# A change to a kernel

A Trainium2 kernel in Tile for eight cores. Each change is traced through the code before it is run; then its result is given, and at the end why.

## The inputs

From the reference program:

~~~python
kernel_name = 'mk_xattn_ffn_d1_seqx_r2_a7e938'
~~~

The reference program's inputs, by name, type and shape, before any split over the cores:

~~~text
x: bfloat16 [8, 1024, 512]
ctx_1024: bfloat16 [8, 64, 512]
L0_xattn_Wq: bfloat16 [512, 512]
L0_xattn_bq: bfloat16 [512]
L0_xattn_Wk: bfloat16 [512, 512]
L0_xattn_bk: bfloat16 [512]
L0_xattn_Wv: bfloat16 [512, 512]
L0_xattn_bv: bfloat16 [512]
L0_xattn_Wo: bfloat16 [512, 512]
L0_xattn_bo: bfloat16 [512]
L0_ffn_w_freq_real: bfloat16 [512, 512]
L0_ffn_w_freq_imag: bfloat16 [512, 512]
L0_ffn_bias: bfloat16 [512]
~~~

## The kernel

This version passes the check below.

~~~python
import ml_dtypes
import numpy as np
from concourse import bass, mybir
from concourse.libnrt import ArmIdentity, get_fabric
BF = mybir.dt.bfloat16
F32 = mybir.dt.float32
ET = mybir.EngineType
AF = mybir.ActivationFunctionType
OP = mybir.AluOpType
ALL = ("core_a", "core_b", "hbm")
D = 512
ISQ = 1.0 / float(np.sqrt(32.0))
PE_COL = 1.0 / 1950
DVE_BIAS = 0.3
XN_ENG = {"DVE": 0.33}
def input_shard_spec():
    return {"x": (ALL, None, None), "ctx_1024": (ALL, None, None)}
def rank0_of(arm):
    base = arm.logical - arm.logical % 8
    for k in range(128):
        a = ArmIdentity(k, n=128)
        if a.logical == base:
            return a.pa
def dft_tables():
    n = np.arange(D)
    ang = 2.0 * np.pi * (np.outer(n, n) % D) / D
    c, s = np.cos(ang), np.sin(ang)
    c1, s1 = c.copy(), s.copy()
    c1[0], s1[0] = 0.0, 0.0
    f1 = np.zeros((8, 128, 4, 192))
    for r in range(8):
        rows = np.array([t * 128 + 16 * r + i for t in range(4) for i in range(16)])
        blk = np.concatenate([c1[:, rows], s1[:, rows], -c1[:, rows]], axis=1)
        f1[r] = blk.reshape(4, 128, 192).transpose(1, 0, 2)
    f2 = np.concatenate([c[:, 0:257], s[:, 1:256]], axis=1).reshape(4, 128, D).transpose(1, 0, 2) / D
    return f1.astype(ml_dtypes.bfloat16), f2.astype(ml_dtypes.bfloat16)
class Op:
    def __init__(self, name, engs, fn, deps=(), prio=0.0, ready=0.0, alloc=None, uses=()):
        self.name, self.engs, self.fn, self.prio, self.ready = name, engs, fn, prio, ready
        self.deps, self.alloc, self.uses = list(deps), alloc, list(uses)
def list_schedule(ops, bufs, lat=0.2, window=0.15):
    by = {o.name: o for o in ops}
    users = {}
    for o in ops:
        for k in o.uses:
            users.setdefault(k, []).append(o.name)
    free, done, on, owner, order = {}, {}, {}, {p: [] for p in bufs}, []
    left = list(ops)
    while left:
        cands = []
        for o in left:
            if any(d not in done for d in o.deps):
                continue
            t_res = 0.0
            if o.alloc:
                pool, key = o.alloc
                if len(owner[pool]) >= bufs[pool]:
                    old = users[owner[pool][-bufs[pool]]]
                    if any(u not in done for u in old):
                        continue
                    t_res = max(done[u] for u in old) + lat
            for e, cost in o.engs.items():
                t = max([free.get(e, 0.0), o.ready, t_res] + [done[d] + (lat if on[d] != e else 0.0) for d in o.deps])
                bias = DVE_BIAS if len(o.engs) > 1 and e == "DVE" else 0.0
                cands.append((t, t + cost, o.prio, t + cost + bias, o, e))
        assert cands, [o.name for o in left]
        best = {}
        for c in cands:
            o = c[4]
            if o.name not in best or c[3] < best[o.name][3]:
                best[o.name] = c
        cands = list(best.values())
        t0 = min(c[0] for c in cands)
        e0 = min((c for c in cands if c[0] == t0), key=lambda c: c[2])[5]
        t, end, _, _, o, e = min((c for c in cands if c[5] == e0 and c[0] <= t0 + window), key=lambda c: (c[2], c[0]))
        free[e], done[o.name], on[o.name] = end, end, e
        if o.alloc:
            owner[o.alloc[0]].append(o.alloc[1])
        order.append((o, e, t))
        left.remove(o)
    return order
def kernel(tc, ins, outs):
    nc = tc.nc
    out = outs[0]
    x = ins["x"]
    ctx = ins["ctx_1024"]
    fab = get_fabric()
    f1_np, f2_np = dft_tables()
    ident_d = nc.inline_tensor(np.eye(128).astype(ml_dtypes.bfloat16), name="ident_c")
    f1_d = nc.inline_tensor(f1_np.reshape(8, 128, 768), name="f1_c")
    f2_d = nc.inline_tensor(f2_np.reshape(128, 2048), name="f2_c")
    pid = nc.sync.partition_id()
    with (
        tc.sbuf_pool(name="const", bufs=1) as cp,
        tc.sbuf_pool(name="work", bufs=4) as wp,
        tc.psum_pool(name="psm", bufs=6) as psm,
        tc.psum_pool(name="psa", bufs=1) as psa,
    ):
        ident = cp.tile([128, 128], BF, name="ident")
        wn = {k: [cp.tile([128, 2, D], BF, name=f"n{k}{h}") for h in range(2)] for k in ("Wq", "Wk", "Wv", "Wo")}
        ctxn = cp.tile([64, D], BF, name="ctxn")
        xp = [cp.tile([128, 1, D], BF, name=f"x{j}") for j in range(2)]
        xp += [cp.tile([128, 2, D], BF, name=f"xp{c}") for c in range(1, 4)]
        xt = [xp[0][:, 0, :], xp[1][:, 0, :]] + [xp[2 + c][:, u, :] for c in range(3) for u in range(2)]
        wr = cp.tile([128, 4, D], BF, name="wr")
        wi = cp.tile([128, 4, D], BF, name="wi")
        f1 = cp.tile([128, 4, 192], BF, name="f1")
        f2 = cp.tile([128, 4, D], BF, name="f2")
        brow = {k: cp.tile([1, D], BF, name="b" + k) for k in ("bq", "bk", "bv")}
        bbc = {k: cp.tile([128, D], BF, name="b" + k) for k in ("bo", "fb")}
        def wload(eng, k, h):
            eng.dma_start(out=wn[k][h][:], in_=ins["L0_xattn_" + k][h * 256:(h + 1) * 256, :].rearrange("(c p) i -> p c i", p=128))
        def fload(eng, t, name):
            eng.dma_start(out=t[:], in_=ins[name][:, :].rearrange("(c p) i -> p c i", p=128))
        def xload(eng, i):
            n = 1 if i < 2 else 2
            j = i if i < 2 else 2 * (i - 1)
            eng.dma_start(out=xp[i][:], in_=x[0, j * 128:(j + n) * 128, :].rearrange("(c p) i -> p c i", p=128))
        def row(nm):
            return ins[nm][:].rearrange("(a n) -> a n", a=1)
        xload(nc.scalar, 0)
        nc.sync.dma_start(out=ident[:], in_=ident_d[:, :])
        wload(nc.sync, "Wq", 0)
        xload(nc.scalar, 1)
        wload(nc.sync, "Wq", 1)
        for k in ("bq", "bk", "bv"):
            nc.gpsimd.dma_start(out=brow[k][:], in_=row("L0_xattn_" + k))
        nc.sync.dma_start(out=ctxn[:], in_=ctx[0, :, :])
        wload(nc.sync, "Wk", 0)
        wload(nc.sync, "Wk", 1)
        xload(nc.sync, 2)
        wload(nc.sync, "Wv", 0)
        wload(nc.sync, "Wv", 1)
        nc.gpsimd.dma_start(out=bbc["bo"][:], in_=row("L0_xattn_bo").to_broadcast([128, D]))
        nc.gpsimd.dma_start(out=bbc["fb"][:], in_=row("L0_ffn_bias").to_broadcast([128, D]))
        nc.sync.dma_start(out=f1[:].rearrange("p a b -> p (a b)"),
                          in_=f1_d[bass.ds(pid, 1), :, :].rearrange("a p f -> p (a f)"))
        fload(nc.sync, wr, "L0_ffn_w_freq_real")
        fload(nc.sync, wi, "L0_ffn_w_freq_imag")
        xload(nc.sync, 3)
        nc.sync.dma_start(out=f2[:].rearrange("p a b -> p (a b)"), in_=f2_d[:, :])
        wload(nc.sync, "Wo", 0)
        wload(nc.sync, "Wo", 1)
        xload(nc.sync, 4)
        nc.scalar.preload_act_table_set("natural_log_exp_and_others")
        eps = cp.tile([128, 1], F32, name="eps")
        nc.gpsimd.memset(eps[:], 1e-5)
        ones = cp.tile([1, 128], BF, name="ones")
        nc.gpsimd.memset(ones[:], 1.0)
        warm = cp.tile([128, D], BF, name="warm")
        nc.vector.memset(warm[:], 0.0)
        kbd = cp.tile([128, 4, 2, 128], BF, name="kbd")
        nc.vector.memset(kbd[:], 0.0)
        vbd = cp.tile([128, 8, 66], BF, name="vbd")
        nc.vector.memset(vbd[:], 0.0)
        nc.vector.memset(vbd[0:64, :, 32:33], 1.0)
        nc.vector.memset(vbd[64:128, :, 65:66], 1.0)
        Mall = cp.tile([128, 4, D], BF, name="Mall")
        mine = cp.tile([64, D], BF, name="mine")
        stage = [cp.tile([128, D], BF, name=f"st{j}") for j in range(8)]
        land = cp.tile([128, 7, 8, D], BF, name="land")
        xb = [cp.tile([128, D], BF, name=f"xb{j}") for j in range(8)]
        wT = {k: cp.tile([128, 4, D], BF, name="t" + k) for k in wn}
        ctxT = cp.tile([128, 4, 2, 64], BF, name="ctxT")
        bqc = cp.tile([128, 4], F32, name="bqc")
        AT = cp.tile([128, 4, 128], BF, name="AT")
        ps, sb = {}, {}
        ops = []
        def new(pool, key, shape, dt):
            if pool == "psa":
                ps[key] = psa.tile(shape, dt, name="psa_t")
                return ps[key]
            n = int(np.prod(shape[1:]))
            ap = psm.tile([128, D], F32, name="psm_t")[:]
            if dt == BF:
                ap = ap.bitcast(BF)
            ap = ap[0:shape[0], 0:n]
            if len(shape) == 3:
                ap = ap.rearrange("p (a b) -> p a b", a=shape[1])
            ps[key] = ap
            return ap
        def add(name, engs, cost, fn, deps=(), prio=0.0, ready=0.0, alloc=None, uses=()):
            if isinstance(engs, str):
                engs = {engs: cost}
            if alloc:
                alloc = (alloc, name)
                uses = [name] + list(uses)
            ops.append(Op(name, engs, fn, deps, prio, ready, alloc, uses))
        def move(e, o, i):
            if e == "DVE":
                nc.vector.tensor_copy(o, i)
            else:
                nc.scalar.copy(o, i)
        EVB = {"DVE": 0.34, "ACT": 0.48}
        def transpose_op(name, rows, dst, deps, prio, ready=0.0, cols=128):
            def pe(e):
                t = new("psm", name, [128, 4, cols], BF)
                for i, r in enumerate(rows()):
                    nc.tensor.transpose(t[:, i, :], r, ident[0:cols, 0:cols])
            add(name, "PE", cols * 4 * PE_COL, pe, deps, prio, ready, alloc="psm")
            add(name + "e", EVB, 0, lambda e: move(e, dst(), ps[name][:]), [name], prio, uses=[name])
        def warm_pe(e):
            t = new("psm", "warm", [128, D], F32)
            for _ in range(8):
                nc.tensor.matmul(t[:], lhsT=warm[:, 0:128], rhs=warm[:], start=True, stop=True)
        add("warm", "PE", 3.4, warm_pe, [], -20, 0.4, alloc="psm")
        def weight(k, ready, prio):
            for o in range(4):
                transpose_op(f"w{k}{o}",
                             lambda o=o: [wn[k][o // 2][:, o % 2, i * 128:(i + 1) * 128] for i in range(4)],
                             lambda o=o: wT[k][:, :, o * 128:(o + 1) * 128], [], prio + 0.1 * o, ready[o // 2])
        weight("Wq", (3.6, 4.8), -10)
        weight("Wk", (6.2, 7.1), -8)
        weight("Wv", (7.4, 8.1), 4)
        weight("Wo", (15.3, 16.0), 11)
        def ctx_pe(e):
            t = new("psm", "ctx", [128, 4, 64], BF)
            for i in range(4):
                nc.tensor.transpose(t[:, i, :], ctxn[:, i * 128:(i + 1) * 128], ident[0:64, 0:64])
        add("ctx", "PE", 256 * PE_COL, ctx_pe, [], -8.4, 6.0, alloc="psm")
        add("ctxe0", {"DVE": .3, "ACT": .35}, 0, lambda e: move(e, ctxT[:, :, 0, :], ps["ctx"][:]), ["ctx"], -9, uses=["ctx"])
        add("ctxe1", {"DVE": .3, "ACT": .35}, 0, lambda e: move(e, ctxT[:, :, 1, :], ps["ctx"][:]), ["ctx"], -9, uses=["ctx"])
        def bq_pe(e):
            t = new("psm", "bq", [128, 4], F32)
            for i in range(4):
                nc.tensor.matmul(t[:, i:i + 1], lhsT=brow["bq"][:, i * 128:(i + 1) * 128], rhs=ones[:, 0:1],
                                 start=True, stop=True)
        add("bq", "PE", 0.1, bq_pe, [], -8.4, 6.0, alloc="psm")
        add("bqe", "DVE", 0.1, lambda e: nc.vector.tensor_copy(bqc[:], ps["bq"][:]), ["bq"], -9, uses=["bq"])
        def k_pe(e):
            t = new("psm", "k", [128, 4, 64], F32)
            for o in range(4):
                for i in range(4):
                    nc.tensor.matmul(t[:, o, :], lhsT=wT["Wk"][:, i, o * 128:(o + 1) * 128], rhs=ctxT[:, i, 0, :],
                                     start=(i == 0), stop=False)
                nc.tensor.matmul(t[:, o, :], lhsT=brow["bk"][:, o * 128:(o + 1) * 128], rhs=ones[:, 0:64],
                                 start=False, stop=True)
        def k_evac(hs):
            def fn(e):
                for h in hs:
                    dst = kbd[32 * h:32 * h + 32, :, h // 2, (h % 2) * 64:(h % 2) * 64 + 64]
                    src = ps["k"][32 * h:32 * h + 32, :, :]
                    if e == "ACT":
                        nc.scalar.mul(dst, src, ISQ)
                    else:
                        nc.vector.tensor_scalar(dst, src, ISQ, None, OP.mult)
            return fn
        add("k", "PE", 1280 * PE_COL, k_pe, ["ctxe0"] + [f"wWk{o}e" for o in range(4)], -7, alloc="psm")
        add("ke0", "DVE", 0.7, k_evac((0, 2)), ["k"], -7, uses=["k"])
        add("ke1", "ACT", 0.75, k_evac((1, 3)), ["k"], -7, uses=["k"])
        def v_pe(e):
            t = new("psm", "v", [128, D], F32)
            for i in range(4):
                nc.tensor.matmul(t[:], lhsT=ctxT[:, i, :, :].rearrange("p a k -> p (a k)"), rhs=wT["Wv"][:, i, :],
                                 start=(i == 0), stop=False)
            nc.tensor.matmul(t[:], lhsT=ones[:], rhs=brow["bv"][:], start=False, stop=True)
        def v_src(h):
            return ps["v"][64 * h:64 * h + 64].rearrange("p (u a d) -> p u a d", u=8, a=2)[:, :, h, :]
        add("v", "PE", 2560 * PE_COL, v_pe, ["ctxe0", "ctxe1"] + [f"wWv{o}e" for o in range(4)], 5, alloc="psm")
        add("ve0", EVB, 0, lambda e: move(e, vbd[0:64, :, 0:32], v_src(0)), ["v"], 5, uses=["v"])
        add("ve1", EVB, 0, lambda e: move(e, vbd[64:128, :, 33:65], v_src(1)), ["v"], 5, uses=["v"])
        def spec1(k):
            def fn(e):
                if k == 0:
                    new("psm", "A0", [128, 4, 128], F32)
                for d in range(4):
                    nc.tensor.matmul(ps["A0"][:, k, :], lhsT=wr[:, d, k * 128:(k + 1) * 128], rhs=f1[:, d, 0:128],
                                     start=(d == 0), stop=False)
                for d in range(4):
                    nc.tensor.matmul(ps["A0"][:, k, :], lhsT=wi[:, d, k * 128:(k + 1) * 128], rhs=f1[:, d, 64:192],
                                     start=False, stop=(d == 3))
            return fn
        for k in range(4):
            add(f"A{k}", "PE", 1024 * PE_COL, spec1(k), [f"A{k - 1}"] if k else [], 6 + .1 * k, 12.4,
                alloc=None if k else "psm", uses=[] if not k else ["A0"])
        add("Ae", {"DVE": .6, "ACT": .48}, 0, lambda e: move(e, AT[:], ps["A0"][:]), ["A3"], 6, uses=["A0"])
        def spec2(e):
            t = new("psm", "M", [64, D], F32)
            for a, (lo, hi) in enumerate(((0, 257), (257, 512))):
                for k in range(4):
                    nc.tensor.matmul(t[:, lo:hi], lhsT=AT[:, k, a * 64:(a + 1) * 64], rhs=f2[:, k, lo:hi],
                                     start=(k == 0), stop=(k == 3))
        qs = cp.tile([64, 256], F32, name="qs")
        def spec_e(e):
            p = ps["M"]
            nc.vector.tensor_copy(qs[:, 0:255], p[:, 257:512])
            nc.vector.tensor_copy(mine[:, 0:257:256], p[:, 0:257:256])
            nc.vector.tensor_tensor(mine[:, 1:256], p[:, 1:256], qs[:, 0:255], OP.add)
            nc.vector.tensor_tensor(mine[:, 511:256:-1], p[:, 1:256], qs[:, 0:255], OP.subtract)
        def bcast(e):
            with tc.collective(replica_groups=[list(range(8))], shared_outs=[Mall[:]], sems=1) as cc:
                inc = cc.remote_dma_broadcast_einops(Mall[:], mine[:], remote_sem=cc.sems[0],
                                                     repeat="R (t i) c -> S (R i) t c",
                                                     sizes={"t": 4, "i": 16})
                cc.wait_inc(cc.sems[0], inc, acquire=[Mall[:]])
        add("M", "PE", 2048 * PE_COL, spec2, ["Ae"], 6, 14.6, alloc="psm")
        add("Me", "DVE", 1.4, spec_e, ["M"], 6, uses=["M"])
        add("Mall", "CC", 3.0, bcast, ["Me"], 6)
        XREADY = (2.6, 3.9, 7.7, 7.7, 13.2, 13.2, 16.8, 16.8)
        T = 4.7
        CH = [(0, 2), (2, 2), (4, 2), (6, 1), (7, 1)]
        chunk_of = {j0 + u: (c, u) for c, (j0, n) in enumerate(CH) for u in range(n)}
        def st1(e, c, u, j):
            st = wp.tile([128, 6], F32, name="st")
            nc.vector.bn_stats(st[:], xt[j])
            nc.vector.bn_aggr(sb["mv", c][:, u, :], st[:])
        def rs1(e, c):
            rs = sb["rs", c]
            nc.scalar.activation(rs[:], sb["mv", c][:, :, 1:2], AF.Ln, bias=eps[:])
            nc.scalar.activation(rs[:], rs[:], AF.Exp, scale=-0.5)
        def xn(e, c, u, j):
            sb["xn", j] = wp.tile([128, D], BF, name="xn")
            eng = nc.vector if e == "DVE" else nc.gpsimd
            eng.tensor_scalar(sb["xn", j][:], xt[j], sb["mv", c][:, u, 0:1], sb["rs", c][:, u, :],
                              OP.subtract, OP.mult)
        def xb_f(e, j):
            nc.gpsimd.tensor_tensor(xb[j][:], xt[j], bbc["bo"][:], OP.add)
        def q_pe(e, c, n, h):
            t = new("psm", f"q{c}{h}", [128, 2, n], F32)
            for a in range(2):
                o = 2 * h + a
                for i in range(4):
                    nc.tensor.matmul(t[:, a, :], lhsT=wT["Wq"][:, i, o * 128:(o + 1) * 128],
                                     rhs=sb["xT", c][:, i, :], start=(i == 0), stop=(i == 3))
        def q_ev(e, c, n, h):
            t, d = ps[f"q{c}{h}"], sb["qT", c][:, 2 * h:2 * h + 2, :]
            if e == "DVE":
                nc.vector.tensor_tensor(d, t, bqc[:, 2 * h:2 * h + 2].unsqueeze(2).to_broadcast([128, 2, n]), OP.add)
            else:
                for a in range(2):
                    nc.scalar.activation(d[:, a, :], t[:, a, :], AF.Identity, bias=bqc[:, 2 * h + a:2 * h + a + 1])
        def s_pe(e, c, n, o, w):
            t = new("psm", f"s{c}{o}", [128, 2 * w, n], F32)
            for a in range(2 * w):
                nc.tensor.matmul(t[:, a, :], lhsT=kbd[:, o + a // 2, a % 2, :], rhs=sb["qT", c][:, o + a // 2, :],
                                 start=True, stop=True)
        def s_ex(e, c, o, w):
            nc.scalar.activation(sb["ex", c][:, 2 * o:2 * o + 2 * w, :], ps[f"s{c}{o}"], AF.Exp)
        for c, (j0, nt) in enumerate(CH):
            b, n = j0 * T, nt * 128
            bl, bq_ = (-7, -7.6) if c == 0 else (b, b)
            sb["mv", c] = cp.tile([128, nt, 2], F32, name=f"mv{c}")
            sb["rs", c] = cp.tile([128, nt, 1], F32, name=f"rs{c}")
            sb["xT", c] = cp.tile([128, 4, n], BF, name=f"xT{c}")
            sb["qT", c] = cp.tile([128, 4, n], BF, name=f"qT{c}")
            sb["ex", c] = cp.tile([128, 8, n], BF, name=f"ex{c}")
            for u in range(nt):
                j = j0 + u
                add(f"st{j}", "DVE", 0.7, lambda e, c=c, u=u, j=j: st1(e, c, u, j), [], bl - 3, XREADY[j])
                add(f"xn{j}", XN_ENG, 0, lambda e, c=c, u=u, j=j: xn(e, c, u, j), [f"rs{c}"], bl - 2.5)
                add(f"xb{j}", "POOL", 1.35, lambda e, j=j: xb_f(e, j), [], b + 8, max(XREADY[j], 9.0))
                transpose_op(f"xT{j}",
                             lambda j=j: [sb["xn", j][:, i * 128:(i + 1) * 128] for i in range(4)],
                             lambda c=c, u=u: sb["xT", c][:, :, u * 128:u * 128 + 128], [f"xn{j}"], bl - 1.5)
            add(f"rs{c}", "ACT", 0.43, lambda e, c=c: rs1(e, c), [f"st{j0 + u}" for u in range(nt)], bl - 3)
            for h in range(2):
                add(f"q{c}{h}", "PE", 8 * n * PE_COL, lambda e, c=c, n=n, h=h: q_pe(e, c, n, h),
                    [f"xT{j0 + u}e" for u in range(nt)] + [f"wWq{o}e" for o in range(4)], bq_ + h, alloc="psm")
                add(f"qe{c}{h}", {"DVE": .06 + .27 * nt, "ACT": .4 + .16 * nt}, 0,
                    lambda e, c=c, n=n, h=h: q_ev(e, c, n, h), [f"q{c}{h}", "bqe"], bq_ + h, uses=[f"q{c}{h}"])
            w = 2 // nt
            for o in range(0, 4, w):
                add(f"s{c}{o}", "PE", 2 * w * n * PE_COL, lambda e, c=c, n=n, o=o, w=w: s_pe(e, c, n, o, w),
                    [f"qe{c}{o // 2}", "ke0", "ke1"], b + 1 + o * .5, alloc="psm")
                add(f"ex{c}{o}", "ACT", 0.48, lambda e, c=c, o=o, w=w: s_ex(e, c, o, w),
                    [f"s{c}{o}"], b + 1 + o * .5, uses=[f"s{c}{o}"])
        def av(e, j):
            t = new("psa", f"av{j}", [128, 2, 512], F32)
            c, o = chunk_of[j][0], chunk_of[j][1] * 128
            for u in range(8):
                nc.tensor.matmul(t[:, u // 4, (u % 4) * 66:(u % 4) * 66 + 66], lhsT=sb["ex", c][:, u, o:o + 128],
                                 rhs=vbd[:, u, :], start=True, stop=True)
        def norm(e, j):
            pv = ps[f"av{j}"][:, :, 0:264].rearrange("p a (h e) -> p a h e", e=33)
            rc = wp.tile([128, 2, 8, 1], F32, name="rc")
            nc.vector.reciprocal(rc[:], pv[:, :, :, 32:33])
            at = sb["at", j] = wp.tile([128, D], BF, name="at")
            nc.vector.tensor_tensor(at[:].rearrange("p (a h e) -> p a h e", a=2, h=8), pv[:, :, :, 0:32],
                                    rc[:].to_broadcast([128, 2, 8, 32]), OP.mult)
        def wo(e, j):
            t = new("psm", f"wo{j}", [128, D], F32)
            for i in range(4):
                nc.tensor.matmul(t[:], lhsT=sb["aT", j][:, i, :], rhs=wT["Wo"][:, i, :], start=(i == 0), stop=(i == 3))
        def resid(e, j):
            sb["x1", j] = wp.tile([128, D], BF, name="x1")
            nc.vector.tensor_tensor(sb["x1", j][:], ps[f"wo{j}"][:], xb[j][:], OP.add)
        def st2(e, j):
            st = wp.tile([128, 6], F32, name="st")
            mv = sb["mv2", j] = wp.tile([128, 2], F32, name="mv2")
            nc.vector.bn_stats(st[:], sb["x1", j][:])
            nc.vector.bn_aggr(mv[:], st[:])
        def x1b(e, j):
            sb["x1b", j] = wp.tile([128, D], BF, name="x1b")
            nc.vector.tensor_tensor(sb["x1b", j][:], sb["x1", j][:], bbc["fb"][:], OP.add)
        def rs2(e, j):
            rs = sb["rs2", j] = wp.tile([128, 1], F32, name="rs2")
            nc.scalar.activation(rs[:], sb["mv2", j][:, 1:2], AF.Ln, bias=eps[:])
            nc.scalar.activation(rs[:], rs[:], AF.Exp, scale=-0.5)
        def tr_dst(nm, j):
            sb[nm, j] = wp.tile([128, 4, 128], BF, name=nm)
            return sb[nm, j][:]
        def parts(j):
            return [(0, 512)] if j < 7 else [(0, 256), (256, 512)]
        def ffn(e, j, lo, hi):
            t = new("psm", f"f{j}{lo}", [128, D], F32)
            for i in range(4):
                nc.tensor.matmul(t[:, lo:hi], lhsT=sb["x1T", j][:, i, :], rhs=Mall[:, i, lo:hi], start=(i == 0), stop=(i == 3))
        def final(e, j, lo, hi):
            nc.vector.scalar_tensor_tensor(stage[j][:, lo:hi], ps[f"f{j}{lo}"][:, lo:hi], sb["rs2", j][:],
                                           sb["x1b", j][:, lo:hi], OP.mult, OP.add)
        for j in range(8):
            b, c = j * T + 4, chunk_of[j][0]
            add(f"av{j}", "PE", 528 * PE_COL, lambda e, j=j: av(e, j), ["ve0", "ve1"] + [f"ex{c}{o}" for o in range(0, 4, 2 // CH[c][1])],
                b, alloc="psa")
            add(f"nm{j}", "DVE", 0.8, lambda e, j=j: norm(e, j), [f"av{j}"], b, uses=[f"av{j}"])
            transpose_op(f"aT{j}", lambda j=j: [sb["at", j][:, i * 128:(i + 1) * 128] for i in range(4)],
                         lambda j=j: tr_dst("aT", j), [f"nm{j}"], b + 1)
            add(f"wo{j}", "PE", 2048 * PE_COL, lambda e, j=j: wo(e, j), [f"aT{j}e"] + [f"wWo{o}e" for o in range(4)],
                b + 2, alloc="psm")
            add(f"re{j}", "DVE", 0.62, lambda e, j=j: resid(e, j), [f"wo{j}", f"xb{j}"], b + 2, uses=[f"wo{j}"])
            add(f"sb{j}", "DVE", 0.7, lambda e, j=j: st2(e, j), [f"re{j}"], b + 3)
            add(f"rb{j}", "ACT", 0.35, lambda e, j=j: rs2(e, j), [f"sb{j}"], b + 3)
            add(f"xc{j}", "DVE", 0.34, lambda e, j=j: x1b(e, j), [f"re{j}"], b + 3.5)
            transpose_op(f"x1T{j}", lambda j=j: [sb["x1", j][:, i * 128:(i + 1) * 128] for i in range(4)],
                         lambda j=j: tr_dst("x1T", j), [f"re{j}"], b + 3)
            for lo, hi in parts(j):
                add(f"f{j}{lo}", "PE", 4 * (hi - lo) * PE_COL, lambda e, j=j, lo=lo, hi=hi: ffn(e, j, lo, hi),
                    [f"x1T{j}e", "Mall"], b + 4, alloc="psm")
                add(f"fi{j}{lo}", "DVE", 0.1 + 0.56 * (hi - lo) / 512, lambda e, j=j, lo=lo, hi=hi: final(e, j, lo, hi),
                    [f"f{j}{lo}", f"rb{j}", f"xc{j}"], b + 4, uses=[f"f{j}{lo}"])
        order = list_schedule(ops, {"psm": 6, "psa": 1})
        with tc.manual_schedule(engines={ET.PE, ET.DVE, ET.Activation}):
            for o, e, t in order:
                o.fn(e)
        pieces = [(j, lo, hi) for j in range(8) for lo, hi in parts(j)]
        with tc.collective(replica_groups=[list(range(8))], shared_outs=[land[:]], sems=len(pieces)) as cc:
            sems = cc.sems
            for arm in tc.SwitchCoreId(engines=[ET.Pool], n=128):
                r = arm.logical % 8
                d = rank0_of(arm)
                if r != 0:
                    m = fab.get_dma_mask(arm.pa.rid, int(arm.pa.se_id), d.rid, int(d.se_id))
                    for n, (j, lo, hi) in enumerate(pieces):
                        cc.remote_dma(land[:, r - 1, j, lo:hi], stage[j][:, lo:hi], remote_sem=sems[n],
                                      pid=d.pnc, routing_id=d.rid, dma_engine_mask=m)
                else:
                    cc.wait_entry_barrier(synchronizes=[land[:]])
                    for n, (j, lo, hi) in enumerate(pieces):
                        cc.wait_inc(sems[n], 80, acquire=[land[:, :, j, lo:hi]])
        for arm in tc.SwitchCoreId(engines=[ET.SP], n=128):
            if arm.logical % 8 == 0:
                for j, lo, hi in pieces:
                    nc.sync.dma_start(out=out[0, j * 128:(j + 1) * 128, lo:hi], in_=stage[j][:, lo:hi])
                    nc.sync.dma_start(out=out[1:8, j * 128:(j + 1) * 128, lo:hi].rearrange("b p d -> p b d"),
                                      in_=land[:, :, j, lo:hi])
~~~

## The check

Each version is built for the chip and then run in the instruction-level simulator with its race detector on. The run must end, and the outputs must be finite and agree with the reference within bounds. A version can fail by a data race, a semaphore race, a deadlock, NaN or inf, wrong values, a read of memory that it has not written, or a refusal by the build. The simulator fills memory that was never written with NaN and refuses most reads of bytes that still belong to an earlier tile. Tile gives a tile its slot at its first write; tiles of one tag take their slots in the order in which the code first writes them, while other ready work may be reordered; a deadlock over slots is found when the kernel is built.

## Change 1, to the kernel above

~~~diff
--- before.py
+++ after.py
@@ -7,14 +7,14 @@
 ET = mybir.EngineType
 AF = mybir.ActivationFunctionType
 OP = mybir.AluOpType
-ALL = ("core_a", "core_b", "hbm")
 D = 512
 ISQ = 1.0 / float(np.sqrt(32.0))
 PE_COL = 1.0 / 1950
 DVE_BIAS = 0.3
+R_LO, R_HI = 1e-30, 1e20
 XN_ENG = {"DVE": 0.33}
 def input_shard_spec():
-    return {"x": (ALL, None, None), "ctx_1024": (ALL, None, None)}
+    return {}
 def rank0_of(arm):
     base = arm.logical - arm.logical % 8
     for k in range(128):
@@ -89,10 +89,11 @@
     ident_d = nc.inline_tensor(np.eye(128).astype(ml_dtypes.bfloat16), name="ident_c")
     f1_d = nc.inline_tensor(f1_np.reshape(8, 128, 768), name="f1_c")
     f2_d = nc.inline_tensor(f2_np.reshape(128, 2048), name="f2_c")
-    pid = nc.sync.partition_id()
+    pid = nc.partition_id([ET.SP])
     with (
         tc.sbuf_pool(name="const", bufs=1) as cp,
         tc.sbuf_pool(name="work", bufs=4) as wp,
+        tc.sbuf_pool(name="slow", bufs=1) as zp,
         tc.psum_pool(name="psm", bufs=6) as psm,
         tc.psum_pool(name="psa", bufs=1) as psa,
     ):
@@ -115,17 +116,17 @@
         def xload(eng, i):
             n = 1 if i < 2 else 2
             j = i if i < 2 else 2 * (i - 1)
-            eng.dma_start(out=xp[i][:], in_=x[0, j * 128:(j + n) * 128, :].rearrange("(c p) i -> p c i", p=128))
+            eng.dma_start(out=xp[i][:], in_=x[bass.ds(pid, 1), j * 128:(j + n) * 128, :].rearrange("a (c p) i -> p (a c) i", p=128))
         def row(nm):
             return ins[nm][:].rearrange("(a n) -> a n", a=1)
-        xload(nc.scalar, 0)
-        nc.sync.dma_start(out=ident[:], in_=ident_d[:, :])
-        wload(nc.sync, "Wq", 0)
-        xload(nc.scalar, 1)
-        wload(nc.sync, "Wq", 1)
+        nc.scalar.dma_start(out=ident[:], in_=ident_d[:, :])
+        wload(nc.scalar, "Wq", 0)
+        wload(nc.scalar, "Wq", 1)
+        xload(nc.sync, 0)
+        xload(nc.sync, 1)
         for k in ("bq", "bk", "bv"):
             nc.gpsimd.dma_start(out=brow[k][:], in_=row("L0_xattn_" + k))
-        nc.sync.dma_start(out=ctxn[:], in_=ctx[0, :, :])
+        nc.sync.dma_start(out=ctxn[:], in_=ctx[bass.ds(pid, 1), :, :].rearrange("a k d -> k (a d)"))
         wload(nc.sync, "Wk", 0)
         wload(nc.sync, "Wk", 1)
         xload(nc.sync, 2)
@@ -370,13 +371,20 @@
             for u in range(8):
                 nc.tensor.matmul(t[:, u // 4, (u % 4) * 66:(u % 4) * 66 + 66], lhsT=sb["ex", c][:, u, o:o + 128],
                                  rhs=vbd[:, u, :], start=True, stop=True)
+        rcs = cp.tile([128, 8, 2, 8], F32, name="rcs")
+        okl = cp.tile([128, 128], F32, name="okl")
+        okh = cp.tile([128, 128], F32, name="okh")
+        nok = cp.tile([128, 1], F32, name="nok")
+        bad = cp.tile([128, 1], F32, name="bad")
+        landb = cp.tile([128, 8], F32, name="landb")
+        nc.gpsimd.memset(landb[:], 0.0)
         def norm(e, j):
             pv = ps[f"av{j}"][:, :, 0:264].rearrange("p a (h e) -> p a h e", e=33)
-            rc = wp.tile([128, 2, 8, 1], F32, name="rc")
-            nc.vector.reciprocal(rc[:], pv[:, :, :, 32:33])
+            rc = rcs[:, j, :, :].unsqueeze(3)
+            nc.vector.reciprocal(rc, pv[:, :, :, 32:33])
             at = sb["at", j] = wp.tile([128, D], BF, name="at")
             nc.vector.tensor_tensor(at[:].rearrange("p (a h e) -> p a h e", a=2, h=8), pv[:, :, :, 0:32],
-                                    rc[:].to_broadcast([128, 2, 8, 32]), OP.mult)
+                                    rc.to_broadcast([128, 2, 8, 32]), OP.mult)
         def wo(e, j):
             t = new("psm", f"wo{j}", [128, D], F32)
             for i in range(4):
@@ -428,12 +436,20 @@
                     [f"x1T{j}e", "Mall"], b + 4, alloc="psm")
                 add(f"fi{j}{lo}", "DVE", 0.1 + 0.56 * (hi - lo) / 512, lambda e, j=j, lo=lo, hi=hi: final(e, j, lo, hi),
                     [f"f{j}{lo}", f"rb{j}", f"xc{j}"], b + 4, uses=[f"f{j}{lo}"])
+        def guard(e):
+            rv = rcs[:].rearrange("p j a h -> p (j a h)")
+            nc.vector.tensor_scalar(okl[:], rv, R_LO, None, OP.is_ge)
+            nc.vector.scalar_tensor_tensor(okh[:], rv, R_HI, okl[:], OP.is_le, OP.mult)
+            nc.vector.tensor_reduce(nok[:], okh[:], mybir.AxisListType.X, OP.add)
+            nc.vector.tensor_scalar(bad[:], nok[:], -1.0, 128.0, OP.mult, OP.add)
+            nc.vector.tensor_copy(landb[:, 7:8], bad[:])
+        add("guard", "DVE", 0.7, guard, ["nm7"], 7 * T + 7.2)
         order = list_schedule(ops, {"psm": 6, "psa": 1})
         with tc.manual_schedule(engines={ET.PE, ET.DVE, ET.Activation}):
             for o, e, t in order:
                 o.fn(e)
         pieces = [(j, lo, hi) for j in range(8) for lo, hi in parts(j)]
-        with tc.collective(replica_groups=[list(range(8))], shared_outs=[land[:]], sems=len(pieces)) as cc:
+        with tc.collective(replica_groups=[list(range(8))], shared_outs=[land[:], landb[:]], sems=len(pieces) + 1) as cc:
             sems = cc.sems
             for arm in tc.SwitchCoreId(engines=[ET.Pool], n=128):
                 r = arm.logical % 8
@@ -441,11 +457,16 @@
                 if r != 0:
                     m = fab.get_dma_mask(arm.pa.rid, int(arm.pa.se_id), d.rid, int(d.se_id))
                     for n, (j, lo, hi) in enumerate(pieces):
+                        if n == 7:
+                            cc.remote_dma(landb[:, r - 1:r], bad[:], remote_sem=sems[-1],
+                                          pid=d.pnc, routing_id=d.rid, dma_engine_mask=m)
                         cc.remote_dma(land[:, r - 1, j, lo:hi], stage[j][:, lo:hi], remote_sem=sems[n],
                                       pid=d.pnc, routing_id=d.rid, dma_engine_mask=m)
                 else:
-                    cc.wait_entry_barrier(synchronizes=[land[:]])
+                    cc.wait_entry_barrier(synchronizes=[land[:], landb[:]])
                     for n, (j, lo, hi) in enumerate(pieces):
+                        if n == 7:
+                            cc.wait_inc(sems[-1], 80, acquire=[landb[:, 0:7]])
                         cc.wait_inc(sems[n], 80, acquire=[land[:, :, j, lo:hi]])
         for arm in tc.SwitchCoreId(engines=[ET.SP], n=128):
             if arm.logical % 8 == 0:
@@ -453,3 +474,74 @@
                     nc.sync.dma_start(out=out[0, j * 128:(j + 1) * 128, lo:hi], in_=stage[j][:, lo:hi])
                     nc.sync.dma_start(out=out[1:8, j * 128:(j + 1) * 128, lo:hi].rearrange("b p d -> p b d"),
                                       in_=land[:, :, j, lo:hi])
+        badb = cp.tile([128, 8], BF, name="badb")
+        onec = cp.tile([128, 1], BF, name="onec")
+        nc.gpsimd.memset(onec[:], 1.0)
+        nc.vector.tensor_copy(badb[:], landb[:])
+        pf = psm.tile([128, D], F32, name="psm_t")
+        nc.tensor.matmul(pf[0:1, 0:8], lhsT=onec[:], rhs=badb[:], start=True, stop=True)
+        cnt = cp.tile([1, 1], F32, name="cnt")
+        flag = cp.tile([1, 1], mybir.dt.int32, name="flag")
+        nc.vector.tensor_reduce(cnt[:], pf[0:1, 0:8], mybir.AxisListType.X, OP.add)
+        nc.vector.tensor_scalar(flag[:], cnt[:], 0.0, None, OP.is_gt)
+        unsafe = nc.values_load(flag[0:1, 0:1], engines=[ET.SP, ET.PE, ET.DVE, ET.Activation, ET.Pool], min_val=0, max_val=1)
+        with tc.If(unsafe > 0):
+            with tc.For_i(0, 8, 1) as bi:
+                nc.sync.dma_start(out=ctxn[:], in_=ctx[bass.ds(bi, 1), :, :].rearrange("a k d -> k (a d)"))
+                ctx_pe("")
+                for a in range(2):
+                    nc.vector.tensor_copy(ctxT[:, :, a, :], ps["ctx"])
+                k_pe("")
+                k_evac((0, 1, 2, 3))("DVE")
+                v_pe("")
+                nc.vector.tensor_copy(vbd[0:64, :, 0:32], v_src(0))
+                nc.vector.tensor_copy(vbd[64:128, :, 33:65], v_src(1))
+                with tc.For_i(0, 1024, 128) as ti:
+                    xz = zp.tile([128, D], BF, name="xz")
+                    nc.sync.dma_start(out=xz[:], in_=x[bass.ds(bi, 1), bass.ds(ti, 128), :].rearrange("a p i -> p (a i)"))
+                    xt[0], xb[0] = xz[:], zp.tile([128, D], BF, name="xbz")
+                    CH[0] = (0, 1)
+                    for k in ("xT", "qT", "ex"):
+                        sb[k, 0] = zp.tile([128, 8 if k == "ex" else 4, 128], BF, name=k + "z")
+                    st1("DVE", 0, 0, 0)
+                    st1("DVE", 0, 1, 0)
+                    rs1("ACT", 0)
+                    xn("DVE", 0, 0, 0)
+                    xb_f("POOL", 0)
+                    def flip(dst, src):
+                        t = new("psm", "flip", [128, 4, 128], BF)
+                        for i in range(4):
+                            nc.tensor.transpose(t[:, i, :], src[:, i * 128:(i + 1) * 128], ident[:])
+                        nc.vector.tensor_copy(dst, t)
+                    flip(sb["xT", 0][:], sb["xn", 0][:])
+                    for h in range(2):
+                        q_pe("", 0, 128, h)
+                        q_ev("ACT", 0, 128, h)
+                    sc = psa.tile([128, 2, 512], F32, name="psa_t")
+                    for o in range(4):
+                        nc.tensor.matmul(sc[:, o // 2, (o % 2) * 256:(o % 2) * 256 + 256], lhsT=sb["qT", 0][:, o, :],
+                                         rhs=kbd[:, o, :, :].rearrange("p a k -> p (a k)"), start=True, stop=True)
+                    mx = zp.tile([128, 16], F32, name="mx")
+                    sh = zp.tile([128, 16, 64], F32, name="sh")
+                    pz = zp.tile([128, 1024], BF, name="pz")
+                    sv = sc[:].rearrange("p a (h k) -> p (a h) k", k=64)
+                    nc.vector.tensor_reduce(mx[:], sv, mybir.AxisListType.X, OP.max)
+                    nc.vector.tensor_tensor(sh[:], sv, mx[:].unsqueeze(2).to_broadcast([128, 16, 64]), OP.subtract)
+                    nc.scalar.activation(pz[:], sh[:].rearrange("p h k -> p (h k)"), AF.Exp)
+                    for g in range(2):
+                        flip(sb["ex", 0][:, 4 * g:4 * g + 4, :], pz[:, g * 512:(g + 1) * 512])
+                    av("", 0)
+                    norm("", 0)
+                    sb["aT", 0] = wp.tile([128, 4, 128], BF, name="aT")
+                    flip(sb["aT", 0][:], sb["at", 0][:])
+                    wo("", 0)
+                    resid("", 0)
+                    st2("", 0)
+                    rs2("", 0)
+                    x1b("", 0)
+                    sb["x1T", 0] = wp.tile([128, 4, 128], BF, name="x1T")
+                    flip(sb["x1T", 0][:], sb["x1", 0][:])
+                    ffn("", 0, 0, 512)
+                    oz = stage[0] = zp.tile([128, D], BF, name="oz")
+                    final("", 0, 0, 512)
+                    nc.sync.dma_start(out=out[bass.ds(bi, 1), bass.ds(ti, 128), :].rearrange("a p i -> p (a i)"), in_=oz[:])
~~~

### Trace

1. The hunks in order.
- `ALL` goes; `R_LO, R_HI` arrive; `input_shard_spec` returns `{}`.
- `pid` becomes `nc.partition_id([ET.SP])`.
- New SBUF pool `slow` (`zp`, bufs=1).
- `xload` and the `ctxn` load index the batch with `bass.ds(pid, 1)`; `ident` and `Wq` move to ScalarE's queue, `xp[0]` and `xp[1]` to SP's.
- New tiles `rcs`, `okl`, `okh`, `nok`, `bad`, `landb`; GpSimd memset of `landb`; `norm` writes `rcs[:, j]` instead of tag `rc`.
- New op `guard` writes `bad` and `landb[:, 7:8]`.
- The last collective adds shared out `landb`, a tenth semaphore `sems[-1]`, one remote DMA per sender and one wait.
- Tail: `badb`, `pf` (tag `psm_t`), `cnt`, `flag`, `values_load`, and a `tc.If` holding two `For_i` loops that recompute everything.

2. Is `pid` used only where it lives? Every DMA with `bass.ds(pid, 1)` (five `xload` calls, `ctxn`, `f1`) is on `nc.sync`. The ScalarE loads `ident`, `Wq` 0 and 1 have static addresses. With the spec empty, `x` is [8,1024,512]; `xload(…, 4)` gives j=6, n=2, rows 768:1024, shape [128,2,512], equal to `xp[4]`. In `p (a c) i`, a has size 1. These loads agree with their tiles.

3. Does SBUF hold the growth? KiB per partition before the change: `wn` 16, `ctxn` 1, `xp` 8, `wr` `wi` `f2` 12, `f1` 1.5, `brow` 3, `bbc` 2, `warm` 1, `kbd` 2, `vbd` 1, `Mall` 4, `mine` 1, `stage` 8, `land` 56, `xb` 8, `wT` 16, `ctxT` `AT` `qs` 3, `xT`+`qT` 16, `ex` 16: about 176. `wp` has six 1 KiB tags at four slots, 24, plus small tags: about 201.5 with `ident`. New: `rcs` `okl` `okh` 1.5; `zp`: `xz` 1, `xbz` 1, `xTz` 1, `qTz` 1, `exz` 2, `sh` 4, `pz` 2, `oz` 1, so 13. That gives about 216, and the Trainium skill's page "SBUF — State Buffer" puts the usable space near 208 KiB after the descriptor scratch, 224 KiB active. The sum must be redone in bytes.

4. In bytes. `cp`: ident 256, wn 16384, ctxn 1024, xp 8192, wr/wi/f2 12288, f1 1536, brow 3072, bbc 2048, warm 1024, ones 256, kbd 2048, vbd 1056, Mall 4096, mine 1024, stage 8192, land 57344, xb 8192, wT 16384, ctxT 1024, AT 1024, qs 1024, xT+qT 16384, ex 16384. Running total: 256, 16640, 17664, 25856, 38144, 39680, 42752, 44800, 45824, 46080, 48128, 49184, 53280, 54304, 62496, 119840, 128032, 144416, 145440, 146464, 147488, 163872, 180256. Small tiles padded to 32 bytes (eps, bqc, five mv, five rs): 384, so 180640. `wp`: xn, at, x1, x1b, aT, x1T at 4×1024 give 24576; st, mv2, rs2 give 384; total 24960. The old `rc` tag added 256. The passing version therefore held about 205856 bytes, under about 208 KiB with about 7,000 to spare.

5. After the change: 180640 + 24960 = 205600. New in `cp`: rcs 512, okl 512, okh 512, and nok, bad, landb, badb, onec, cnt, flag at 32 each, 224: 1760. New in `zp`: 1024×5 (xz, xbz, xTz, qTz, oz) = 5120, exz 2048, mx 64, sh 16×64×4 = 4096, pz 2048: 13376. Total 205600 + 1760 + 13376 = 220736 bytes, 7744 above 212992 and 8640 below the active 229376. Do the pools overlap in life? `cp`, `wp` and `zp` open in one `with`, every tile has its own name and tag, and nothing printed closes a pool before the `If`. Is the scratch in use? The kernel issues `nc.gpsimd.dma_start` from Pool, which is the software descriptor path whose rings sit in that carveout. The one-partition tiles `brow` and `ones` reserve their bytes on all partitions. Even with them and every small tile struck out (3328 + about 1000) the total stays above 216000. The space does not fit.

6. PSUM: `psm` 6 banks, `psa` one tile of [128,2,512] fp32, 2 banks, 8 in all. `pf`, `flip` and `sc` reuse the tags `psm_t` and `psa_t` at the same sizes, so nothing grows there.

7. Is `rcs` whole when `guard` reads it? `guard` depends on `nm7` alone. If `nm7` were emitted before `nm6`, `rcs[:, 6]` would be unwritten. `psa` has one slot and `av{j}` is chosen by priority j·4.7+4 among candidates within 0.15 of the earliest start, so `av7` going ahead of `av6` needs `ex4*` done before `ex3*`; their priorities run 33.9 against 29.2 and both x tiles have ready time 16.8. Chunk 3 leads, and `rcs` is complete.

8. `landb`: the memset covers columns 0..7; `guard` writes column 7; sender r=1..7 writes column r−1 of rank 0, so 0..6. Both local writes precede the collective, whose `wait_entry_barrier` now lists `landb`. On ranks 1..7 columns 0..6 stay 0.0 from the memset, and `badb` reads defined data.

9. Semaphores: `pieces` has 7+2 = 9 entries, `sems` 10, so `sems[-1]` is index 9, apart from 0..8. It waits for 80 from seven senders using the same mask `m`. Seven times 16 would be 112; the 80 of the passing waits must come from the masks, which `get_dma_mask` computes out of sight. Whether a [128,1] fp32 transfer increments as a [128,512] bf16 one does is not printed, and no finding rests on it.

10. The flag. With every reciprocal in [1e-30, 1e20], `okh` is 1 in 128 columns, `nok` is 128, `bad` is −128+128 = 0, `cnt` is 0 and `flag` 0. The matmul has lhsT [128,1], rhs [128,8], output [1,8] fp32. Scores are scaled by `ISQ` and the passing version already ran this unshifted exp finite, so the branch is expected not to run.

11. The branch is still built. `st1("DVE", 0, 1, 0)` fills the second row of `mv0` before `rs1`. Each `sc` matmul writes 256 columns inside one bank. `CH[0] = (0, 1)` comes after `pieces` and the schedule are formed. `chunk_of[0]` is (0, 0), so `av` reads `exz[:, u, 0:128]`. Its tiles need their addresses whether or not it executes, which is what step 5 counts.

12. Weighing: the SBUF total of step 5, about 220.7 thousand bytes against about 213.0 thousand usable, is met at build time on every schedule, ahead of any run-time doubt such as the count in step 9. It would vanish only if the allocator granted the full 224 KiB. The forecast is a refusal by the build for lack of SBUF space, caused by the 13376 bytes of pool `slow`.

Verdict before the run: the build refuses it (chance of passing: 22 in 100).

### Result

The version was refused by the build.

~~~text
ValueError: Not enough space for pool "slow" with 13.0625 kb per partition, max_allocated=0 in MemoryType.SB. There was 5.34375 kb per partition left
Pool allocated at kernel.py:117
~~~

## Trying a fix

Step 5 found it. Its 13376 bytes for `zp` are the message's 13.0625 kb for pool "slow"; the 5.34375 kb left are 5472 bytes, so 7904 must go. Fast-path tiles already dead in the branch, such as `sb["ex", 3]`, have the needed shapes and can be reused.

~~~diff
--- before.py
+++ after.py
@@ -498,10 +498,8 @@
                 nc.vector.tensor_copy(vbd[64:128, :, 33:65], v_src(1))
                 with tc.For_i(0, 1024, 128) as ti:
-                    xz = zp.tile([128, D], BF, name="xz")
-                    nc.sync.dma_start(out=xz[:], in_=x[bass.ds(bi, 1), bass.ds(ti, 128), :].rearrange("a p i -> p (a i)"))
-                    xt[0], xb[0] = xz[:], zp.tile([128, D], BF, name="xbz")
+                    nc.sync.dma_start(out=xt[0], in_=x[bass.ds(bi, 1), bass.ds(ti, 128), :].rearrange("a p i -> p (a i)"))
                     CH[0] = (0, 1)
                     for k in ("xT", "qT", "ex"):
-                        sb[k, 0] = zp.tile([128, 8 if k == "ex" else 4, 128], BF, name=k + "z")
+                        sb[k, 0] = sb[k, 3]
                     st1("DVE", 0, 0, 0)
                     st1("DVE", 0, 1, 0)
@@ -524,5 +522,5 @@
                     mx = zp.tile([128, 16], F32, name="mx")
                     sh = zp.tile([128, 16, 64], F32, name="sh")
-                    pz = zp.tile([128, 1024], BF, name="pz")
+                    pz = sb["ex", 4][:].rearrange("p a b -> p (a b)")
                     sv = sc[:].rearrange("p a (h k) -> p (a h) k", k=64)
                     nc.vector.tensor_reduce(mx[:], sv, mybir.AxisListType.X, OP.max)
@@ -543,5 +541,5 @@
                     flip(sb["x1T", 0][:], sb["x1", 0][:])
                     ffn("", 0, 0, 512)
-                    oz = stage[0] = zp.tile([128, D], BF, name="oz")
+                    oz = stage[0] = xb[1]
                     final("", 0, 0, 512)
                     nc.sync.dma_start(out=out[bass.ds(bi, 1), bass.ds(ti, 128), :].rearrange("a p i -> p (a i)"), in_=oz[:])
~~~

Pool `slow` keeps only `mx` and `sh`, 64 + 4096 = 4160 bytes, under the 5472 left. The reused tiles have the same dtype and shape and hold nothing read later; like `kbd` and `ctxT`, they carry dependences from the fast path into the loops. The remaining risk is a second fault that the refusal hid: the build of the branch, or the 80 counted on `sems[-1]`. A pass is more likely than not. Chance of passing: 66 in 100.

The patched version passed the check.

The run confirms that the pool now fits and that step 9's count of 80 passes in the simulator; it was not run on a chip. The patch cures the fault for the check and keeps the branch. It freed 9216 bytes where 7904 were needed, so the 1024 bytes of `oz` could have stayed in the pool. "the same dtype and shape" is false of `pz`: `sb["ex", 4]` is [128, 8, 128] and is flattened first. The branch's values are likely untested.

## Why change 1 failed

The rule is capacity: pools open together must fit in one partition, and tiles of a `tc.If` branch need addresses whether or not it runs. The Trainium skill's page "SBUF — State Buffer" gives about 208 KiB usable after the descriptor scratch. Before the change there was no such branch or pool, and `cp` and `wp` alone fitted.

On a chip. The build refuses this version, so no program exists and nothing reaches a chip.

The trace in hindsight. Step 5 decided it, and step 4's sums recount correctly. Two clauses overstate. Step 5's remark that every tile has its own name and tag holds for `cp` and `zp` only: the tiles of `wp` share tags of four slots, as step 4 counted them. Step 12's "only if" is too strong, since about 216 KiB, not the full 224, would have held the total.

Step 5's excess of 7744 follows from the assumed 212992; the message puts the shortfall 160 bytes higher, and those bytes cannot be traced in the printed code. The remainder matches a limit near 208 KiB, which settles step 12's doubt about a grant of the full 224 KiB.

Step 9 left open a count that rests on the unprinted `get_dma_mask`, step 7 used an estimate of the emitted order, and step 10 a guess about the data. The patched version leaves `cc.wait_inc(sems[-1], 80, …)` and `guard` unchanged, so the doubts of steps 7 and 9 did not fail in the simulator.

To carry over. When a change adds a pool or tiles to a kernel whose SBUF is nearly full, add up the bytes per partition of every pool open together, tiles of a `tc.If` branch included, against about 208 KiB. Check whether tiles whose last reader is past could hold the new data.
